# A change to a kernel

A Trainium2 kernel in raw Bass. Each change is traced through the code before it is run; then its result is given, and at the end why.

## The inputs

From the reference program:

~~~python
kernel_name = 'mk_xattn_seq_d1_seqx_r4_4a12cb'
~~~

The reference program's inputs, by name, type and shape:

~~~text
x: float32 [4, 512, 320]
ctx_2048: float32 [4, 512, 512]
fside_Bx4x4_0: float32 [4, 4, 4]
L0_xattn_w_q: float32 [320, 320]
L0_xattn_w_k: float32 [512, 320]
L0_xattn_w_v: float32 [512, 320]
L0_xattn_w_k_ip: float32 [512, 320]
L0_xattn_w_v_ip: float32 [512, 320]
L0_xattn_w_out: float32 [320, 320]
L0_xattn_b_out: float32 [320]
~~~

## The kernel

This version passes the check below. Parts that the changes do not touch are left out, as marked.

~~~python
import concourse.bass as bass
from concourse import mybir
from contextlib import ExitStack
def cross_attention_kernel(
    nc: bass.Bass,
    x: bass.AP,
    x_t: bass.AP,
    ctx_t: bass.AP,
    ctx_ip_t: bass.AP,
    bbox: bass.AP,
    w_q: bass.AP,
    w_k: bass.AP,
    w_v: bass.AP,
    w_k_ip: bass.AP,
    w_v_ip: bass.AP,
    w_out: bass.AP,
    b_out: bass.AP,
    grid: bass.AP,
    eye: bass.AP,
    out: bass.AP,
):
    fp32 = mybir.dt.float32
    f32r = mybir.dt.float32r
    ALU = mybir.AluOpType
    ACT = mybir.ActivationFunctionType
    AX = mybir.AxisListType
    B, S, D = x.shape
    C = ctx_t.shape[1]
    H, DH, NIP = 20, D // 20, 8
    T = ctx_t.shape[2] - NIP
    NEG = -10000.0
    GH = 4
    NG = H // GH
    NT = 4
    QT, KT = S // NT, T // NT
    HT = 128 // DH
    NC = C // 128
    TILES = [(t, min(128, D - 128 * t)) for t in range((D + 127) // 128)]
    ND = len(TILES)
    PARTS = 2
    PAIRS = [(0, 0), (0, 1), (1, 0)]
    SR = DH * len(PAIRS)
    HALF = 64
    RUN, AGAIN = (1, 0), (0, 2)
    FILLS = 2 * 2 * 2
    STEPS, SLOTS = NG * NT, GH
    UNITS = STEPS * SLOTS
    LEAD = 6
    WIDE = STEPS - LEAD + 1
    SCALE = float(DH) ** -0.5
    MIDDLE = [
        [("q", 0, 2)],
        [("q", 0, 1), ("k", 0, 1)],
        [("mt", 1, 1), ("k", 0, 2)],
        [("k", 0, 1), ("q", 1, 1)],
        [("q", 1, 2)],
        [("k", 1, 2)],
        [("mt", 2, 1), ("k", 1, 2)],
        [("pt", 0, 1), ("qk", 2, 2)],
        [("pt", 1, 1), ("qk", 2, 2)],
        [("oip", 0, 1), ("oip", 1, 1)],
        [("mt", 3, 1), ("oip", 2, 1), ("v", 0, 1)],
        [("v", 0, 3)],
        [("f", 0, 3), ("f", 1, 1)],
        [("f", 1, 2), ("v", 1, 2)],
        [("mt", 4, 1), ("v", 1, 2), ("v", 2, 1)],
        [("v", 2, 3), ("v", 3, 1)],
        [("v", 3, 3)],
        [("f", 2, 3), ("ipk", 0, 1)],
        [("mt", 0, 1), ("ipk", 1, 1)],
        [("f", 3, 3), ("ipt", 0, 1), ("ipt", 1, 1)],
    ]
    FIRST = [
        [("kip", 0, 1)],
        [("vip", 0, 4)],
        [("mt", 1, 1), ("ipk_first", 0, 1)],
        [("ipk_first", 1, 1), ("q", 0, 1)],
        [("q", 0, 2)],
        [("k", 0, 2)],
        [("mt", 2, 1), ("k", 0, 2)],
        [("ipt_first", 0, 1), ("ipt_first", 1, 1)],
        [("q", 1, 2)],
        [("q", 1, 1), ("k", 1, 1)],
        [("mt", 3, 1), ("k", 1, 2)],
        [("k", 1, 1), ("qk", 2, 1)],
        [("qk", 2, 2)],
        [("qk", 2, 1), ("v", 0, 2)],
        [("mt", 4, 1), ("v", 0, 2), ("v", 1, 1)],
        [("v", 1, 3)],
        [("v", 2, 3)],
        [("v", 2, 1), ("v", 3, 3)],
        [("mt", 0, 1), ("v", 3, 1), ("ipk", 0, 1), ("ipk", 1, 1)],
        [("ipt", 0, 1), ("ipt", 1, 1)],
    ]
    FINAL = [
        [], [], [("mt", 1, 1)], [],
        [("pt", 0, 1)],
        [("pt", 1, 1)],
        [("mt", 2, 1), ("oip", 0, 1)],
        [("oip", 1, 1)],
        [("oip", 2, 1)],
        [("f", 0, 3)],
        [("mt", 3, 1)],
        [("f", 1, 3)],
        [],
        [("f", 2, 3)],
        [("mt", 4, 1)],
        [("f", 3, 3)],
        [("pt_last", 0, 1)],
        [("den", NG - 2, 1), ("num", NG - 2, 1)],
        [("pt_last", 1, 1)],
        [],
    ]
    PIECES = {"q": ND, "k": NC, "qk": NC, "v": NC, "f": ND, "vip": NC}
    BEFORE_MX = [("q", 0), ("k", 0), ("q", 1), ("k", 1), ("qk", 2)]
    AHEAD = [[("v", 0, 4), ("v", 1, 4), ("v", 2, 2)]]
    WITH_MX = [[("v", 2, 1)], [("v", 2, 1)], [("v", 3, 1)], [("v", 3, 1)], [("v", 3, 1)], [("v", 3, 1)],
               [], [], [("mt", 0, 1)], [], [], []]
    WARM_UP = 6
    PROJ = [("q", 0), ("k", 0), ("q", 1), ("k", 1), ("qk", 2)]
    NP = len(PROJ)
    STORES = [1] * (NP - 1) + [2]
    def steps_of(b):
        return FIRST if b == 0 else FINAL if b == B - 1 else MIDDLE
    def pieces_of(steps):
        begun, found = {}, []
        for step in steps:
            found.append([])
            for kind, i, n in step:
                for _ in range(n):
                    c = begun.get((kind, i), 0)
                    begun[kind, i] = c + 1
                    found[-1].append(((kind, i), c))
        return found
    def is_end(task, c):
        return c == PIECES.get(task[0], 1) - 1
    def ends_of(b):
        found = {}
        for s, step in enumerate(pieces_of(steps_of(b))):
            for n, (task, c) in enumerate(step):
                if is_end(task, c):
                    late = n == len(step) - 1 and s < STEPS - 1
                    found.setdefault((s + 1, 1) if late else (s, SLOTS - 1), []).append(task)
        return found
    def batch_of(task, b):
        if task[0] == "kip":
            return 0
        if task[0] in ("q", "k", "qk", "v", "ipk", "ipt") or task == ("mt", 0):
            return b + 1
        return b - 1 if task[0] in ("pt", "oip", "f") else b
    PRO, EPI = "prologue", "epilogue"
    TURN = {}
    def take_turns():
        order = [(PRO, (task, c)) for task in BEFORE_MX for c in range(PIECES.get(task[0], 1))]
        order += [(PRO, piece) for step in pieces_of(AHEAD + WITH_MX) for piece in step]
        for b in range(B):
            order += [(b, piece) for step in pieces_of(steps_of(b)) for piece in step]
        order += [(EPI, (("oip", t), 0)) for t in range(ND)]
        held, used, since, ended = [None] * NW, [0] * NW, [-3, -2, -1], 0
        for n, (phase, (task, c)) in enumerate(order):
            if c == 0:
                bank = min((k for k in range(NW) if held[k] is None), key=lambda k: since[k])
                held[bank] = task
                TURN[phase, task] = [bank, used[bank], None]
                used[bank] += 1
            bank = TURN[phase, task][0]
            if is_end(task, c):
                ended += 1
                held[bank], since[bank] = None, n
                TURN[phase, task][2] = ended
    NW = 3
    take_turns()
    def done(phase, task):
        return TURN[phase, task][2]
    def made_in(b):
        return PRO if b == 0 else b - 1
    def phase_of_mt(n):
        b, g = n // NG, n % NG
        return (made_in(b), ("mt", 0)) if g == 0 else (b, ("mt", g))
    ctx = ExitStack()
    with ctx:
        def sb(name, shape, dt=fp32):
            return ctx.enter_context(nc.sbuf_tensor(name, shape, dt))
        def pb(name):
            return ctx.enter_context(nc.psum_tensor(name, [128, 512], fp32))
        def sem(name):
            return ctx.enter_context(nc.semaphore(name))
        wqd = sb("wqd", [128, ND, D])
        wkd = sb("wkd", [128, NC, D])
        wv = sb("wv", [128, NC, D])
        wo = sb("wo", [128, ND, D])
        wip = sb("wip", [128, NC, D])
        bias = sb("bias", [128, D])
        idf = sb("idf", [128, 128])
        pick = sb("pick", [128, 2, GH * DH])
# ... lines 196 to 204 left out
        P = sb("P", [KT, 2, GH, S])
# ... lines 206 to 217 left out
        kipp = sb("kipp", [128, PARTS, ND, B * NIP])
        kipb = sb("kipb", [128, ND, PARTS, B, 2 * HT * NIP])
        own = sb("own", [128, 2, HT])
        ipk = sb("ipk", [128, 2, S])
        vips = sb("vips", [B * NIP, D])
        vblocks = sb("vblocks", [128, B, ND, 128])
        vb = sb("vb", [128, ND, 128])
        ips = sb("ips", [128, NT, H * NIP])
        ipp = sb("ipp", [128, NT, H * NIP])
        ipmax = sb("ipmax", [128, NT * H])
        ipden = sb("ipden", [128, NT * H])
        pT = sb("pT", [128, 2, S])
        boxes = sb("boxes", [128, B, 4, 4])
        gxy = sb("gxy", [128, NT, 2])
        compared = sb("compared", [128, 4, B * NT * 4])
        anyin = sb("anyin", [128, B * NT])
        mask = sb("mask", [128, B, NT, NIP])
        parts_d = nc.dram_tensor("parts_scratch", [NP, PARTS * 128, S], fp32, kind="Internal").ap()
        vip_d = nc.dram_tensor("vip_scratch", [B * NIP, D], fp32, kind="Internal").ap()
        den_d = nc.dram_tensor("den_scratch", [NG, GH, S], fp32, kind="Internal").ap()
        st_bank = [pb(f"st_bank{i}") for i in range(2)]
        mx_bank = [pb(f"mx_bank{i}") for i in range(2)]
        pv_bank = pb("pv_bank")
        work = [pb(f"work{i}") for i in range(NW)]
        wide_bank = st_bank + mx_bank
        tail_bank = mx_bank + st_bank
        x_in, c_in, xres_in = sem("x_in"), sem("c_in"), sem("xres_in")
        wq_in, wk_in, wv_in, wo_in = sem("wq_in"), sem("wk_in"), sem("wv_in"), sem("wo_in")
        wip_in, eye_in, box_in, cip_in, bias_in = (sem("wip_in"), sem("eye_in"), sem("box_in"),
                                                   sem("cip_in"), sem("bias_in"))
        wq_dims, wk_dims, wip_dims = sem("wq_dims"), sem("wk_dims"), sem("wip_dims")
        zeroed_v, zeroed_p = sem("zeroed_v"), sem("zeroed_p")
        work_done = sem("work_done")
        work_free = [sem(f"work_free{i}") for i in range(NW)]
        first_part = [sem(f"first_part{i}") for i in range(NP)]
        parts_out = [sem(f"parts_out{i}") for i in range(NP)]
        stacked = [sem(f"stacked{t}") for t in range(ND)]
        values_made = sem("values_made")
        mx_done, mx_read = sem("mx_done"), sem("mx_read")
        m_rows = sem("m_rows")
        st_done, exp_done, pv_done = sem("st_done"), sem("exp_done"), sem("pv_done")
        og_made = sem("og_made")
        placed = [sem(f"placed{g}") for g in range(NG)]
        den_placed = [sem(f"den_placed{t}") for t in range(ND)]
        den_in = [sem("den_in_even"), sem("den_in_odd")]
        den_inv, den_out, normed = sem("den_inv"), sem("den_out"), sem("normed")
        own_made, kip_first, kip_parts, kip_made = sem("own_made"), sem("kip_first"), sem("kip_parts"), sem("kip_made")
        vip_out, vblocks_in, vb_made = sem("vip_out"), sem("vblocks_in"), sem("vb_made")
        box_step, mask_made = sem("box_step"), sem("mask_made")
# ... lines 267 to 275 left out
        def drained(phase, task):
            bank, uses, _ = TURN[phase, task]
            return work_free[bank], uses + 1
        def bank_of(phase, task):
            return work[TURN[phase, task][0]]
        def columns_by_dim(weights, ordered, t, odd):
            rows = TILES[t][1]
            n = rows // DH // 2
            at = slice(128 * t, 128 * t + rows)
            nch = ordered.shape[1]
            return (ordered[:, :, at].rearrange("p c (d two h) -> p two c d h", d=DH, h=n)[:, odd],
                    weights[:, 0:nch, at].rearrange("p c (h two d) -> p two c d h", two=2, d=DH)[:, odd])
        def scratch_of(kind, t):
            rows = TILES[t][1]
            if rows == 128:
                return parts_d[2 * t + kind], rows
            return parts_d[NP - 1, kind * PARTS * rows:(kind + 1) * PARTS * rows], rows
        def stores_of(i):
            for kind, t in ([(i % 2, i // 2)] if i < NP - 1 else [(0, ND - 1), (1, ND - 1)]):
                scratch, rows = scratch_of(kind, t)
                r = 0 if rows == 128 else kind * rows
                yield scratch[0:PARTS * rows].rearrange("(i r) s -> r i s", i=PARTS), parts[r:r + rows, i]
        def halves_of(kind, t):
            scratch, rows = scratch_of(kind, t)
            stack, width = (qst, S) if kind == 0 else (kst, T)
            pairs_of_heads = slice(t * HT // 2, (t * HT + rows // DH) // 2)
            for odd in range(2):
                source = scratch[0:PARTS * rows].rearrange("(r two h) s -> two r h s", two=2, h=rows // DH // 2)[odd]
                for slot, n in ((RUN[kind], PARTS), (AGAIN[kind], 1)):
                    at = odd * HALF + slot * DH
                    yield stack[at:at + n * DH, pairs_of_heads, :], source[0:n * DH, :, 0:width]
        @block.sync
        def _(sp):
            def load_x(b):
                for t, rows in TILES:
                    sp.dma_start(xT[0:rows, t, :], x_t[b, 128 * t:128 * t + rows]).then_inc(x_in, 16)
            def load_ctx(b):
                sp.dma_start(cT[:, :, :], ctx_t[b].rearrange("(c p) n -> p c n", p=128)).then_inc(c_in, 16)
            def store_parts(i, b):
                sp.wait_ge(*drained(made_in(b), PROJ[i]))
                if b > 0:
                    sp.wait_ge(stacked[i // 2], 16 * FILLS * b)
                for scratch, source in stores_of(i):
                    sp.dma_start(scratch, source).then_inc(parts_out[i], 16)
            def fill_stack(kind, t, b, units_done):
                tile = 2 * t + kind if t < ND - 1 else NP - 1
                sp.wait_ge(parts_out[tile], 16 * STORES[tile] * (b + 1))
                if units_done is None:
                    sp.wait_ge(zeroed_p, 2)
                else:
                    sp.wait_ge(st_done, units_done)
                for stack, source in halves_of(kind, t):
                    sp.dma_start(stack, source).then_inc(stacked[t], 16)
            def fill_stacks(t, b, units_done):
                fill_stack(0, t, b, units_done)
                fill_stack(1, t, b, units_done)
            def place_den(b, g):
                n = NG * b + g
                sp.wait_ge(og_made, n + 1)
                if n >= 2:
                    sp.wait_ge(den_out, 16 * (n - 1))
                sp.dma_start(denc[:, n % 2, :], og[DH:128:2 * DH, n % 2, :].rearrange("j (r w) -> j r w", r=128 // GH)).then_inc(den_in[n % 2], 16)
            def place_num(b, g):
                n = NG * b + g
                t, r = g // 2, (g % 2) * GH * DH
                if b > 0 and (b, ("oip", t)) in TURN:
                    sp.wait_ge(*drained(b, ("oip", t)))
                for j in range(GH):
                    sp.dma_start(num[r + j * DH:r + (j + 1) * DH, t, :], og[2 * DH * j:2 * DH * j + DH, n % 2, :]).then_inc(placed[g], 16)
            def load_residual(b):
                if b > 0:
                    sp.wait_ge(stored, 16 * NT * b)
                sp.dma_start(xres[:, :, :], x[b].rearrange("(n p) d -> p n d", p=QT)).then_inc(xres_in, 16)
            def store_output(b, i):
                sp.wait_ge(*drained(b + 1, ("f", i)))
                sp.dma_start(out[b, i * QT:(i + 1) * QT], ob[:, i]).then_inc(stored, 16)
            def store_ip_values():
                sp.wait_ge(*drained(0, ("vip", 0)))
                sp.dma_start(vip_d, vips[:, :]).then_inc(vip_out, 16)
            def lay_blocks(heads):
                sp.wait_ge(vip_out, 16)
                sp.wait_ge(zeroed_p, 3)
                for h in heads:
                    t, r = h // HT, h % (2 * HT) * NIP
                    sp.dma_start(vblocks[r:r + NIP, :, t, h % HT * DH:(h % HT + 1) * DH],
                                 vip_d.rearrange("(b k) c -> k b c", k=NIP)[:, :, h * DH:(h + 1) * DH]).then_inc(vblocks_in, 16)
            def place_last_group(b):
                n = NG * b + NG - 1
                place_den(b, NG - 1)
                for j in range(GH):
                    sp.dma_start(num[j * DH:(j + 1) * DH, ND - 1, :], og[2 * DH * j:2 * DH * j + DH, n % 2, :]).then_inc(placed[NG - 1], 16)
# ... lines 367 to 372 left out
            store_parts(0, 0)
            fill_stack(0, 0, 0, None)
            sp.wait_ge(stacked[0], 16 * FILLS)
            store_parts(2, 0)
# ... lines 377 to 413 left out
            for b in range(1, B - 1):
# ... lines 415 to 431 left out
                store_output(b - 1, 1)
                fill_stacks(1, b + 1, UNITS * b + 16 * SLOTS)
                place_den(b, 3)
                place_num(b, 3)
# ... lines 436 to 441 left out
            b = B - 1
            fill_stacks(2, b, UNITS * b)
            place_last_group(b - 1)
            place_den(b, 0)
# ... lines 446 to 462 left out
        def _(pe):
            def wait_drained(phase, tasks):
                for bank in range(NW):
                    counts = [drained(phase, task)[1] for task in tasks if TURN[phase, task][0] == bank]
                    if counts:
                        pe.wait_ge(work_free[bank], max(counts))
            def piece(which, c, b, phase):
                kind, i = which
                at, uses, _ = TURN[phase, which]
                bank = work[at]
                ends = is_end(which, c)
                if c == 0 and uses > 0:
                    pe.wait_ge(work_free[at], uses)
                if kind == "q":
                    if i == 0 and c == 0:
                        pe.wait_ge(x_in, 16 * ND * (b + 1))
                    last = nc.tensor.matmul(bank[:, :], wqd[:, c, 128 * i:128 * (i + 1)],
                                            xT[:, c, :], start=(c == 0), stop=ends)
                elif kind == "k":
                    if i == 0 and c == 0:
                        pe.wait_ge(c_in, 16 * (b + 1))
                    last = nc.tensor.matmul(bank[:, :], wkd[:, c, 128 * i:128 * (i + 1)],
                                            cT[:, c, :], start=(c == 0), stop=ends)
                elif kind == "qk":
                    if c < ND:
                        nc.tensor.matmul(bank[0:64, :], wqd[:, c, 128 * i:D], xT[:, c, :],
                                         start=(c == 0), stop=(c == ND - 1))
                    last = nc.tensor.matmul(bank[64:128, :], wkd[:, c, 128 * i:D], cT[:, c, :],
                                            start=(c == 0), stop=ends)
                elif kind == "v":
                    last = nc.tensor.matmul(bank[0:KT, 0:D], cT[:, c, i * KT:(i + 1) * KT], wv[:, c, :],
                                            start=(c == 0), stop=ends)
                elif kind == "mt":
                    n = NG * b + i
                    pe.wait_ge(mx_read, SLOTS * NT * (n + 1))
                    last = nc.tensor.transpose(bank[0:GH * NT, 0:128], mrow[:, n % 2, :], idf[:, :])
                elif kind in ("ipk", "ipk_first"):
                    if kind == "ipk_first" and i == 0:
                        pe.wait_ge(kip_made, PARTS * ND)
                    wait_drained(made_in(b), [("q", 0), ("q", 1)] if i == 0 else [("qk", 2)])
                    tiles = (0, 1) if i == 0 else (2,)
                    for m, (pq, pk) in enumerate(PAIRS):
                        for t in tiles:
                            rows = TILES[t][1]
                            cols = 128 if rows == 128 else rows // DH * NIP
                            last = nc.tensor.matmul(bank[0:cols, :], kipb[0:rows, t, pk, b, 0:cols].bitcast(f32r),
                                                    parts[0:rows, 2 * t, pq, :].bitcast(f32r),
                                                    start=(m == 0 and t == tiles[0]),
                                                    stop=(m == len(PAIRS) - 1 and t == tiles[-1]))
                elif kind in ("ipt", "ipt_first"):
                    wait_drained(phase, [(kind.replace("ipt", "ipk"), j) for j in range(2)])
                    for n in (2 * i, 2 * i + 1):
                        at = n % 2 * H * NIP
                        nc.tensor.transpose(bank[:, at:at + 128], ipk[:, 0, n * QT:(n + 1) * QT], idf[:, :])
                        last = nc.tensor.transpose(bank[:, at + 128:at + H * NIP], ipk[0:H * NIP - 128, 1, n * QT:(n + 1) * QT],
                                                   idf[0:H * NIP - 128, 0:H * NIP - 128])
                elif kind in ("pt", "pt_last"):
                    pe.wait_ge(ip_probs, b + 1)
                    cols = min(128, H * NIP - 128 * i)
                    for n in range(NT):
                        last = nc.tensor.transpose(bank[0:cols, n * QT:(n + 1) * QT],
                                                   ipp[:, n, 128 * i:128 * i + cols], idf[:, :])
                elif kind == "oip":
                    if i == 0:
                        if phase == EPI:
                            wait_drained(B - 1, [("pt_last", 0), ("pt_last", 1)])
                        else:
                            wait_drained(phase, [("pt", 0), ("pt", 1)])
                        pe.wait_ge(vb_made, b + 1)
                    last = nc.tensor.matmul(bank[0:TILES[i][1], :], vb[:, i, 0:TILES[i][1]], pT[:, i // 2, :],
                                            start=True, stop=True)
                elif kind == "f":
                    if i == 0 and c == 0:
                        pe.wait_ge(wo_in, 16 * ND)
                        wait_drained(phase, [("oip", t) for t in range(ND)])
                    last = nc.tensor.matmul(bank[:, 0:D], oT[:, c, i * QT:(i + 1) * QT], wo[:, c, :],
                                            start=(c == 0), stop=ends)
                elif kind in ("den", "num"):
                    n = NG * b + i
                    pe.wait_ge(og_made, n + 1)
                    pe.wait_ge(pick_made, 1)
                    last = nc.tensor.matmul(bank[64:64 + GH * DH, :], pick[:, 1 if kind == "den" else 0, :],
                                            og[:, n % 2, :], start=True, stop=True)
                elif kind == "kip":
                    pe.wait_ge(cip_in, 16)
                    pe.wait_ge(wip_dims, 2 * ND)
                    for t, rows in TILES:
                        for cc in range(NC):
                            last = nc.tensor.matmul(bank[0:rows, t * B * NIP:(t + 1) * B * NIP],
                                                    wipd[:, cc, 128 * t:128 * t + rows], cipT[:, cc, :],
                                                    start=(cc == 0), stop=(cc == NC - 1))
                elif kind == "vip":
                    if c == 0:
                        pe.wait_ge(wip_in, 32)
                    last = nc.tensor.matmul(bank[0:B * NIP, 0:D], cipT[:, c, :], wip[:, c, :],
                                            start=(c == 0), stop=ends)
                if ends:
                    last.then_inc(work_done, 1)
            def st(b, s, j, wide, first_wide):
                g, kt = s // NT, s % NT
                h = g * GH + j
                i = UNITS * b + s * SLOTS + j
                if kt == 0 and j == 0:
                    pe.wait_ge(m_rows, 16 * (NG * b + g + 1))
                if first_wide and j >= 2:
                    pe.wait_ge(mx_read, UNITS * (b + 1))
                elif wide and not first_wide:
                    pe.wait_ge(exp_done, i - 3)
                elif i >= 2:
                    pe.wait_ge(exp_done, i - 1)
                bank = wide_bank[j] if wide else st_bank[j % 2]
                at = j % 2 * HALF
                nc.tensor.matmul(bank[0:KT, :], kst[at:at + SR + 1, h // 2, kt * KT:(kt + 1) * KT].bitcast(f32r),
                                 qst[at:at + SR + 1, h // 2, :].bitcast(f32r),
                                 start=True, stop=True).then_inc(st_done, 1)
            def mx(b, u, j):
                g, n = u // NT, u % NT
                h = g * GH + (j ^ 1)
                i = UNITS * b + u * SLOTS + j
                if n == 0 and j == 0 and g % 2 == 0:
                    pe.wait_ge(stacked[g // 2], 16 * FILLS * (b + 1))
                if i >= 2:
                    pe.wait_ge(mx_read, i - 1)
                at = h % 2 * HALF
                nc.tensor.matmul(mx_bank[j % 2][:, 0:T], qst[at:at + SR, h // 2, n * QT:(n + 1) * QT].bitcast(f32r),
                                 kst[at:at + SR, h // 2, :].bitcast(f32r),
                                 start=True, stop=True).then_inc(mx_done, 1)
            def pv(b, s):
                g, kt = s // NT, s % NT
                if kt == 0:
                    pe.wait_ge(values_made, NG * b + g + 1)
                    if NG * b + g > 0:
                        pe.wait_ge(og_made, NG * b + g)
                pe.wait_ge(exp_done, UNITS * b + (s + 1) * SLOTS)
                for j in range(GH):
                    last = nc.tensor.matmul(pv_bank[32 * j:32 * (j + 1), :], vaug[:, kt, g * GH + j, :],
                                            P[:, s % 2, j, :], start=(kt == 0), stop=(kt == NT - 1))
                last.then_inc(pv_done, 1)
            def before(b, s):
                if s > 0:
                    pv(b, s - 1)
                elif b > 0:
                    pv(b - 1, STEPS - 1)
            def iteration(b):
                has_next = b < B - 1
                pieces = pieces_of(steps_of(b))
                for s in range(STEPS):
                    wide = not has_next and s >= WIDE
                    u = s + LEAD
                    for first in range(0, SLOTS, 2):
                        for j in (first, first + 1):
                            st(b, s, j, wide, wide and s == WIDE)
                            if u < STEPS:
                                mx(b, u, j)
                            elif has_next:
                                mx(b + 1, u - STEPS, j)
                        if first == (2 if wide else 0):
                            before(b, s)
                            early = 2 if pieces[s] and pieces[s][0][0][0] == "mt" else 1
                            for which, c in pieces[s][:early]:
                                piece(which, c, batch_of(which, b), b)
                    for which, c in pieces[s][early:]:
                        piece(which, c, batch_of(which, b), b)
            pe.wait_ge(zeroed_v, 1)
            for _ in range(WARM_UP):
                nc.tensor.matmul(work[2][:, :], pT[:, 1, 0:128], pT[:, 1, :], start=True, stop=True)
            pe.wait_ge(zeroed_v, 5)
            for which in BEFORE_MX:
                if which[0] in ("q", "qk"):
                    pe.wait_ge(wq_dims, 2 * (which[1] + 1))
                if which[0] in ("k", "qk"):
                    pe.wait_ge(wk_dims, 2 * (which[1] + 1))
                for c in range(PIECES[which[0]]):
                    piece(which, c, 0, PRO)
            pe.wait_ge(wv_in, 16)
            for which, c in pieces_of(AHEAD)[0]:
                piece(which, c, 0, PRO)
            for p, pieces in enumerate(pieces_of(AHEAD + WITH_MX)[1:]):
                for j in (p % 2 * 2, p % 2 * 2 + 1):
                    mx(0, p // 2, j)
                for which, c in pieces:
                    piece(which, c, 0, PRO)
            for b in range(B):
                iteration(b)
            piece(("oip", 0), 0, B - 1, EPI)
            pv(B - 1, STEPS - 1)
            piece(("oip", 1), 0, B - 1, EPI)
            pe.wait_ge(og_made, NG * B)
            pe.wait_ge(pick_made, 1)
            nc.tensor.matmul(pv_bank[0:GH * DH, :], pick[:, 1, :], og[:, (NG * B - 1) % 2, :],
                             start=True, stop=True).then_inc(picked, 1)
            piece(("oip", 2), 0, B - 1, EPI)
            wait_drained(EPI, [("oip", 0)])
            nc.tensor.matmul(bank_of(EPI, ("oip", 0))[0:GH * DH, :], pick[:, 0, :], og[:, (NG * B - 1) % 2, :],
                             start=True, stop=True).then_inc(picked, 1)
            pe.wait_ge(mx_read, UNITS * B)
            pe.wait_ge(exp_done, UNITS * B)
            def tail_project(i, t):
                return nc.tensor.matmul(tail_bank[i][:, 0:D], oT[:, t, i * QT:(i + 1) * QT], wo[:, t, :],
                                        start=(t == 0), stop=(t == ND - 1))
            for i in range(NT):
                tail_project(i, 0)
            wait_drained(EPI, [("oip", 1)])
            for i in range(NT):
                tail_project(i, 1)
# ... lines 668 to 670 left out
        def _(act):
            def copy_out(dst, src, phase, which):
                nc.scalar.activation(dst, src, ACT.Copy).then_inc(drained(phase, which)[0], 1)
            def task(which, b, phase):
                kind, i = which
                if kind in ("oip", "f", "den", "num", "pt_last"):
                    return
                bank = bank_of(phase, which)
                act.wait_ge(work_done, done(phase, which))
                if which in PROJ:
# ... lines 681 to 683 left out
                    nc.scalar.activation(parts[:, n, 0, :].bitcast(f32r), bank[:, :], ACT.Copy).then_inc(first_part[n], 1)
                elif kind == "v":
                    if i == 0 and b > 0:
                        act.wait_ge(values_made, NG * b)
                    copy_out(vst[:, i, :], bank[0:KT, 0:D], phase, which)
                elif kind == "mt":
                    n = NG * b + i
                    if n > 0:
                        act.wait_ge(m_rows, 16 * n)
                    copy_out(mT[:, :].bitcast(f32r), bank[0:GH * NT, 0:128], phase, which)
                    put_maxima(i, phase, which)
                elif kind in ("ipk", "ipk_first"):
                    if b > 0:
                        earlier = (0, ("ipt_first", 1)) if b == 1 else (b - 2, ("ipt", 1))
                        act.wait_ge(work_done, done(*earlier))
                    rows = 128 if i == 0 else H * NIP - 128
                    nc.scalar.activation(ipk[0:rows, i, :], bank[0:rows, :], ACT.Copy,
                                         scale=SCALE).then_inc(drained(phase, which)[0], 1)
                elif kind in ("ipt", "ipt_first"):
                    if b > 0:
                        act.wait_ge(ip_masked, b)
                    copy_out(ips[:, 2 * i:2 * i + 2, :], bank[:, 0:2 * H * NIP].rearrange("p (n c) -> p n c", n=2), phase, which)
                elif kind == "pt":
                    cols = min(128, H * NIP - 128 * i)
                    copy_out(pT[0:cols, i, :], bank[0:cols, :], phase, which)
                elif kind == "kip":
                    w = B * NIP
                    nc.scalar.activation(kipf[:, 0:2, :], bank[:, 0:2 * w].rearrange("p (t m) -> p t m", t=2),
# ... lines 712 to 716 left out
                    nc.scalar.activation(kipp[0:64, 0, 2, :].bitcast(f32r), kipf[0:64, 2, :], ACT.Copy).then_inc(kip_first, 1)
                elif kind == "vip":
                    copy_out(vips[:, :], bank[0:B * NIP, 0:D], phase, which)
            def put_maxima(g, phase, which):
                act.wait_ge(*drained(phase, which))
                act.dma_start(qst[SR:128:HALF, g * GH // 2:(g + 1) * GH // 2, :].rearrange("o h s -> o (h s)"),
                              mT[:, :]).then_inc(m_rows, 16)
            def exp(b, s, j, wide):
                i = UNITS * b + s * SLOTS + j
                act.wait_ge(st_done, i + 1)
                step = STEPS * b + s
                if j == 0 and step >= 2:
                    act.wait_ge(pv_done, step - 1)
                bank = wide_bank[j] if wide else st_bank[j % 2]
                nc.scalar.activation(P[:, s % 2, j, :], bank[0:KT, :], ACT.Exp,
                                     scale=SCALE).then_inc(exp_done, 1)
            def take_output(b, g):
                n = NG * b + g
                act.wait_ge(pv_done, NT * (n + 1))
                if n >= 2:
                    earlier = n - 2
                    act.wait_ge(den_in[earlier % 2], 16 * (earlier // 2 + 1))
                    act.wait_ge(placed[earlier % NG], 16 * GH * (earlier // NG + 1))
                nc.scalar.activation(og[:, n % 2, :], pv_bank[:, :], ACT.Copy).then_inc(og_made, 1)
            def iteration(b):
                has_next = b < B - 1
                tasks = ends_of(b)
                for s in range(STEPS):
                    wide = not has_next and s >= WIDE
                    for j in range(SLOTS):
                        exp(b, s, j, wide)
                        if j == (3 if wide else 1) and s % NT == 0:
                            if s > 0:
                                take_output(b, s // NT - 1)
                            elif b > 0:
                                take_output(b - 1, NG - 1)
                        for which in tasks.get((s, j), []):
                            task(which, batch_of(which, b), b)
                        if (s, j) == (12, 0):
                            act.wait_ge(ip_shifted, b + 1)
                            nc.scalar.activation(ipp[:, :, :], ipp[:, :, :], ACT.Exp).then_inc(ip_exp, 1)
                if not has_next:
                    take_output(b, NG - 1)
            act.dma_start(wk[:, :, :], w_k.rearrange("(c p) d -> p c d", p=128)).then_inc(wk_in, 16)
            act.dma_start(boxes[:, :, :, :].rearrange("p b m c -> p (b m c)"),
                          bbox.rearrange("b m c -> (b m c)").unsqueeze(0).broadcast_to([128, B * 16])).then_inc(box_in, 16)
            act.dma_start(gxy[:, :, :], grid.rearrange("(n p) c -> p n c", p=QT)).then_inc(box_in, 16)
            act.wait_ge(wq_in, 32)
            act.wait_ge(zeroed_v, 5)
            for t in range(ND):
                for odd in range(2):
                    ordered, natural = columns_by_dim(wq, wqd, t, odd)
                    nc.scalar.activation(ordered, natural, ACT.Copy).then_inc(wq_dims, 1)
            tasks = BEFORE_MX + [which for step in pieces_of(AHEAD + WITH_MX) for which, c in step if is_end(which, c)]
            for which in tasks:
                task(which, 0, PRO)
# ... lines 773 to 784 left out
        def _(dve):
            def task(which, b, phase):
                kind, i = which
                if kind not in ("q", "k", "qk", "oip", "f", "den", "num", "pt_last"):
                    return
                bank = bank_of(phase, which)
                free = drained(phase, which)[0]
                if which in PROJ:
                    p = PROJ.index(which)
                    dve.wait_ge(first_part[p], b + 1)
                    nc.vector.tensor_tensor(parts[:, p, 1, :].bitcast(f32r), bank[:, :], parts[:, p, 0, :],
                                            ALU.subtract).then_inc(free, 1)
                    return
                dve.wait_ge(work_done, done(phase, which))
                if kind == "oip":
                    rows = TILES[i][1]
                    dve.wait_ge(normed, ND * b + i + 1)
                    nc.vector.tensor_tensor(oT[0:rows, i, :], bank[0:rows, :], num[0:rows, i, :],
                                            ALU.add).then_inc(free, 1)
                elif kind == "f":
                    if i == 0:
                        dve.wait_ge(res_made, b + 1)
                    nc.vector.tensor_tensor(ob[:, i, :], bank[:, 0:D], xres[:, i, :], ALU.add).then_inc(free, 1)
                elif kind == "pt_last":
                    cols = min(128, H * NIP - 128 * i)
                    nc.vector.tensor_copy(pT[0:cols, i, :], bank[0:cols, :]).then_inc(free, 1)
                elif kind == "den":
                    nc.vector.reciprocal(tail_inv[64:128, :], bank[64:128, :]).then_inc(free, 1)
                elif kind == "num":
                    dve.wait_ge(*drained(phase, ("den", i)))
                    nc.vector.tensor_tensor(num[64:128, i // 2, :], bank[64:128, :], tail_inv[64:128, :],
                                            ALU.mult).then_inc(free, 1)
            def row_max(b, u, j):
                n = u % NT
                group = NG * b + u // NT
                i = UNITS * b + u * SLOTS + j
                if n == 0 and j == 0 and group >= 2:
                    dve.wait_ge(work_done, done(*phase_of_mt(group - 2)))
                dve.wait_ge(mx_done, i + 1)
                head = j ^ 1
                at = (head % 2 * 2 + head // 2) * NT + n
                nc.vector.tensor_reduce(mrow[:, group % 2, at:at + 1].bitcast(f32r), mx_bank[j % 2][:, 0:T],
                                        axis=AX.X, op=ALU.max).then_inc(mx_read, 1)
            def lay_values(b, g):
                if g == 0:
                    for i in range(NT):
                        dve.wait_ge(*drained(made_in(b), ("v", i)))
                if b == 0:
                    dve.wait_ge(zeroed_p, 4)
                else:
                    dve.wait_ge(pv_done, STEPS * (b - 1) + NT * (g + 1))
                nc.vector.tensor_copy(
                    vaug[:, :, g * GH:(g + 1) * GH, 0:DH],
                    vst[:, :, g * GH * DH:(g + 1) * GH * DH].rearrange("p n (h d) -> p n h d", d=DH)).then_inc(values_made, 1)
            def invert_den(b, g):
                n = NG * b + g
                dve.wait_ge(den_in[n % 2], 16 * (n // 2 + 1))
                nc.vector.reciprocal(denc[:, n % 2, :], denc[:, n % 2, :]).then_inc(den_inv, 1)
            def finish_image_keys():
                dve.wait_ge(kip_first, 3)
                nc.vector.tensor_tensor(kipp[:, 1, 0:2, :].bitcast(f32r), kipf[:, 0:2, :], kipp[:, 0, 0:2, :],
                                        ALU.subtract).then_inc(kip_parts, 1)
                nc.vector.tensor_tensor(kipp[0:64, 1, 2, :].bitcast(f32r), kipf[0:64, 2, :], kipp[0:64, 0, 2, :],
                                        ALU.subtract).then_inc(kip_parts, 1)
            def spread_image_keys():
                dve.wait_ge(kip_parts, 2)
                dve.wait_ge(own_made, 2)
                dve.wait_ge(zeroed_p, 6)
                for t, rows in TILES:
                    n, at = rows // DH, 64 * (t % 2)
                    whose = own[0:rows, 0 if rows == 128 else 1, 0:n].unsqueeze(1).unsqueeze(3).broadcast_to([rows, B, n, NIP])
                    for i in range(PARTS):
                        nc.vector.tensor_tensor(
                            kipb[0:rows, t, i, :, at:at + n * NIP].rearrange("p b (h k) -> p b h k", k=NIP).bitcast(f32r),
                            kipp[0:rows, i, t, :].rearrange("p (b k) -> p b k", k=NIP).unsqueeze(2).broadcast_to([rows, B, n, NIP]),
                            whose, ALU.mult).then_inc(kip_made, 1)
            LAY = [{(19, j): j for j in range(NG - 1)}, {(17, 0): 0, (17, 2): 1, (18, 2): 2, (19, 0): 3}]
            def iteration(b):
                has_last, has_next = b > 0, b < B - 1
                tasks = ends_of(b)
                for s in range(STEPS):
                    for j in range(SLOTS):
                        u = s + LEAD
                        if u < STEPS:
                            row_max(b, u, j)
                        elif has_next:
                            row_max(b + 1, u - STEPS, j)
                        for which in tasks.get((s, j), []):
                            task(which, batch_of(which, b), b)
                        if (s, j) == (1, 2) and not has_last:
                            finish_image_keys()
                        if (s, j) == (1, 3) and not has_last:
                            spread_image_keys()
                        if (s, j) == (1, 0) and has_last:
                            lay_values(b, NG - 1)
                        if has_next and (s, j) in LAY[has_last]:
                            lay_values(b + 1, LAY[has_last][s, j])
                        if (s, j) == (2, 0) and has_last:
                            invert_den(b - 1, NG - 1)
                        if (s % NT, j) == (2, 0) and s > 2 and (has_next or s < 18):
# ... lines 885 to 924 left out
            nc.vector.tensor_scalar(mask_rows[:, :, 0:4], anyin[:, :].unsqueeze(2).broadcast_to([128, B * NT, 4]),
                                    NEG, None, ALU.mult).then_inc(mask_made, 1)
            dve.wait_ge(eye_in, 16)
            nc.vector.tensor_copy(pick[:, :, :].rearrange("p c (j d) -> p c j d", j=GH),
# ... lines 929 to 945 left out
            def tail_invert(i):
                q = slice(i * QT, (i + 1) * QT)
                nc.vector.reciprocal(tail_inv[0:rows, q], den_bank[0:rows, q]).then_inc(tail_inverted, 1)
            def tail_heads(i):
                q = slice(i * QT, (i + 1) * QT)
                dve.wait_ge(tail_inverted, i + 1)
                nc.vector.tensor_tensor(tail_num[0:rows, q], num_bank[0:rows, q], tail_inv[0:rows, q],
                                        ALU.mult).then_inc(tail_normed, 1)
                dve.wait_ge(tail_normed, i + 1)
                nc.vector.tensor_tensor(oT[0:rows, ND - 1, q], bank_of(EPI, ("oip", ND - 1))[0:rows, q],
                                        tail_num[0:rows, q], ALU.add).then_inc(tail_made, 1)
            def tail_output(i):
                dve.wait_ge(tail_f, i + 1)
                nc.vector.tensor_tensor(ob[:, i, :], tail_bank[i][:, 0:D], xres[:, i, :], ALU.add).then_inc(tail_ob, 1)
# ... lines 960 to 964 left out
            dve.wait_ge(picked, 2)
            dve.wait_ge(work_done, done(EPI, ("oip", ND - 1)))
            tail_heads(0)
            tail_invert(1)
# ... lines 969 to 979 left out
        def _(pool):
            def spread_den(b, g):
                n = NG * b + g
                t, r = g // 2, (g % 2) * GH * DH
                pool.wait_ge(den_inv, n + 1)
                pool.dma_start(den_d[g].rearrange("j (r w) -> j r w", r=128 // GH), denc[:, n % 2, :]).then_inc(den_out, 16)
                pool.wait_ge(den_out, 16 * (n + 1))
                if b > 0:
                    pool.wait_ge(normed, ND * (b - 1) + t + 1)
                pool.dma_start(den[r:r + GH * DH, t, :],
                               den_d[g].unsqueeze(1).broadcast_to([GH, DH, S])).then_inc(den_placed[t], 16)
            def normalise(b, t):
                rows = TILES[t][1]
                groups = range(2 * t, min(2 * t + 2, NG))
                for g in groups:
                    pool.wait_ge(placed[g], 16 * GH * (b + 1))
                pool.wait_ge(den_placed[t], 16 * len(groups) * (b + 1))
                nc.gpsimd.tensor_tensor(out=num[0:rows, t], in0=num[0:rows, t], in1=den[0:rows, t],
                                        op=ALU.mult).then_inc(normed, 1)
            def add_bias(b):
                pool.wait_ge(xres_in, 16 * (b + 1))
                nc.gpsimd.tensor_tensor(out=xres[:, :, :], in0=xres[:, :, :],
                                        in1=bias[:, :].unsqueeze(1).broadcast_to([128, NT, D]),
                                        op=ALU.add).then_inc(res_made, 1)
            heads = ipp[:, :, :].rearrange("p n (h k) -> p (n h) k", k=NIP)
            def mask_scores(b):
                for i in range(2):
                    pool.wait_ge(*(drained(0, ("ipt_first", i)) if b == 0 else drained(b - 1, ("ipt", i))))
                if b > 0:
                    pool.wait_ge(work_done, done(b, ("pt", 1)))
                for n in range(NT):
                    last = nc.gpsimd.tensor_tensor(
                        out=ipp[:, n].rearrange("p (h k) -> p h k", k=NIP),
                        in0=ips[:, n].rearrange("p (h k) -> p h k", k=NIP),
                        in1=mask[:, b, n, :].unsqueeze(1).broadcast_to([128, H, NIP]), op=ALU.add)
                last.then_inc(ip_masked, 1)
            def shift(b):
                pool.wait_ge(ip_max, b + 1)
                nc.gpsimd.tensor_tensor(out=heads, in0=heads, in1=ipmax[:, :].unsqueeze(2).broadcast_to([128, NT * H, NIP]),
                                        op=ALU.subtract).then_inc(ip_shifted, 1)
            def probabilities(b):
                pool.wait_ge(ip_inv, b + 1)
                nc.gpsimd.tensor_tensor(out=heads, in0=heads, in1=ipden[:, :].unsqueeze(2).broadcast_to([128, NT * H, NIP]),
                                        op=ALU.mult).then_inc(ip_probs, 1)
            def lay_ip_values(b):
                if b == 0:
                    pool.wait_ge(vblocks_in, 16 * H)
                else:
                    pool.wait_ge(work_done, done(b, ("oip", 2)))
                nc.gpsimd.tensor_copy(vb[:, :, :], vblocks[:, b, :, :]).then_inc(vb_made, 1)
            def iteration(b):
# ... lines 1031 to 1074 left out
_INS = ['fside_Bx4x4_0', 'L0_xattn_w_q', 'L0_xattn_w_k', 'L0_xattn_w_v',
        'L0_xattn_w_k_ip', 'L0_xattn_w_v_ip', 'L0_xattn_w_out', 'L0_xattn_b_out']
def kernel(**inputs):
# ... lines 1078 to 1083 left out
    def give(name, a):
        arrays[name] = a
        args.append(nc.dram_tensor(name, a.shape, _mybir.dt.from_np(a.dtype), kind="ExternalInput").ap())
# ... lines 1087 to 1096 left out
    def line(n):
        c = _np.arange(n, dtype=_np.float32) * (_np.float32(1) / _np.float32(n - 1))
        c[-1] = 1
        return c
# ... lines 1101 to 1105 left out
    args.append(nc.dram_tensor("out_0_dram", shape, _mybir.dt.float32, kind="ExternalOutput").ap())
# ... lines 1107 to 1110 left out
~~~

## The check

Each version is built for the chip and then run in the instruction-level simulator with its race detector on. The run must end, and the outputs must be finite and agree with the reference within bounds. A version can fail by a data race, a semaphore race, a deadlock, NaN or inf, wrong values, a read of memory that it has not written, or a refusal by the build. The simulator fills memory that was never written with NaN and refuses most reads of bytes that still belong to an earlier tile. The race detector takes semaphore waits and drains, with what follows from them, as order. Queue order serves between TensorE's matmuls and transposes, except in the row-tile case below; on another engine it does not order a compute instruction's write after an earlier compute instruction's read, whatever the distance. It also counts as data races, when nothing orders them, two engines on one PSUM bank and 32-partition quadrant, reads included; two matmuls from different row tiles of one tiling mode into one bank and quadrant; and two Pool instructions in which different Q7 cores both read or both write the same 16 partitions, the cores being counted from each operand's start partition. A wait on an engine's compute instruction covers its earlier compute instructions. Most reads of SBUF or PSUM bytes last written under another tensor's name are refused, padding included.

## Change 1, to the kernel above

~~~diff
--- before.py
+++ after.py
@@ -46,7 +46,6 @@
     STEPS, SLOTS = NG * NT, GH
     UNITS = STEPS * SLOTS
     LEAD = 6
-    WIDE = STEPS - LEAD + 1
     SCALE = float(DH) ** -0.5
     MIDDLE = [
         [("q", 0, 2)],
@@ -93,19 +92,19 @@
         [("ipt", 0, 1), ("ipt", 1, 1)],
     ]
     FINAL = [
-        [], [], [("mt", 1, 1)], [],
-        [("pt", 0, 1)],
-        [("pt", 1, 1)],
-        [("mt", 2, 1), ("oip", 0, 1)],
+        [], [("pt", 0, 1)], [("mt", 1, 1)], [("pt", 1, 1)],
+        [("oip", 0, 1)],
         [("oip", 1, 1)],
+        [("mt", 2, 1)],
         [("oip", 2, 1)],
-        [("f", 0, 3)],
-        [("mt", 3, 1)],
-        [("f", 1, 3)],
-        [],
-        [("f", 2, 3)],
-        [("mt", 4, 1)],
-        [("f", 3, 3)],
+        [("f", 0, 1)],
+        [("f", 0, 2)],
+        [("mt", 3, 1), ("f", 1, 1)],
+        [("f", 1, 2)],
+        [("f", 2, 1)],
+        [("f", 2, 2)],
+        [("mt", 4, 1), ("f", 3, 1)],
+        [("f", 3, 2)],
         [("pt_last", 0, 1)],
         [("den", NG - 2, 1), ("num", NG - 2, 1)],
         [("pt_last", 1, 1)],
@@ -159,7 +158,10 @@
         held, used, since, ended = [None] * NW, [0] * NW, [-3, -2, -1], 0
         for n, (phase, (task, c)) in enumerate(order):
             if c == 0:
-                bank = min((k for k in range(NW) if held[k] is None), key=lambda k: since[k])
+                free = range(1 if phase == B - 1 else NW)
+                if phase == B - 1 and not LENT:
+                    LENT.extend(used)
+                bank = min((k for k in free if held[k] is None), key=lambda k: since[k])
                 held[bank] = task
                 TURN[phase, task] = [bank, used[bank], None]
                 used[bank] += 1
@@ -168,7 +170,7 @@
                 ended += 1
                 held[bank], since[bank] = None, n
                 TURN[phase, task][2] = ended
-    NW = 3
+    NW, LENT = 3, []
     take_turns()
     def done(phase, task):
         return TURN[phase, task][2]
@@ -239,7 +241,7 @@
         mx_bank = [pb(f"mx_bank{i}") for i in range(2)]
         pv_bank = pb("pv_bank")
         work = [pb(f"work{i}") for i in range(NW)]
-        wide_bank = st_bank + mx_bank
+        wide_bank = st_bank + work[1:]
         tail_bank = mx_bank + st_bank
         x_in, c_in, xres_in = sem("x_in"), sem("c_in"), sem("xres_in")
         wq_in, wk_in, wv_in, wo_in = sem("wq_in"), sem("wk_in"), sem("wv_in"), sem("wo_in")
@@ -558,15 +560,15 @@
                                             start=(c == 0), stop=ends)
                 if ends:
                     last.then_inc(work_done, 1)
-            def st(b, s, j, wide, first_wide):
+            def st(b, s, j, wide):
                 g, kt = s // NT, s % NT
                 h = g * GH + j
                 i = UNITS * b + s * SLOTS + j
                 if kt == 0 and j == 0:
                     pe.wait_ge(m_rows, 16 * (NG * b + g + 1))
-                if first_wide and j >= 2:
-                    pe.wait_ge(mx_read, UNITS * (b + 1))
-                elif wide and not first_wide:
+                if wide and s == 0 and j >= 2:
+                    pe.wait_ge(work_free[j - 1], LENT[j - 1])
+                elif wide and s > 0:
                     pe.wait_ge(exp_done, i - 3)
                 elif i >= 2:
                     pe.wait_ge(exp_done, i - 1)
@@ -607,18 +609,19 @@
                 has_next = b < B - 1
                 pieces = pieces_of(steps_of(b))
                 for s in range(STEPS):
-                    wide = not has_next and s >= WIDE
                     u = s + LEAD
                     for first in range(0, SLOTS, 2):
                         for j in (first, first + 1):
-                            st(b, s, j, wide, wide and s == WIDE)
+                            st(b, s, j, not has_next)
                             if u < STEPS:
                                 mx(b, u, j)
                             elif has_next:
                                 mx(b + 1, u - STEPS, j)
-                        if first == (2 if wide else 0):
+                        if first == 0:
                             before(b, s)
                             early = 2 if pieces[s] and pieces[s][0][0][0] == "mt" else 1
+                            if not has_next:
+                                early = 0
                             for which, c in pieces[s][:early]:
                                 piece(which, c, batch_of(which, b), b)
                     for which, c in pieces[s][early:]:
@@ -742,10 +745,9 @@
                 has_next = b < B - 1
                 tasks = ends_of(b)
                 for s in range(STEPS):
-                    wide = not has_next and s >= WIDE
                     for j in range(SLOTS):
-                        exp(b, s, j, wide)
-                        if j == (3 if wide else 1) and s % NT == 0:
+                        exp(b, s, j, not has_next)
+                        if j == 1 and s % NT == 0:
                             if s > 0:
                                 take_output(b, s // NT - 1)
                             elif b > 0:
~~~

### Trace

1. Hunks in diff order.
 - `WIDE` removed.
 - `FINAL` reordered: `pt` moves to steps 1 and 3, `oip` to 4, 5 and 7, `f` to 8-15 in pieces of one and two.
 - `take_turns`: tasks of phase B-1 may take bank 0 only; `LENT` stores the `used` counts at that moment.
 - `NW, LENT = 3, []`.
 - `wide_bank = st_bank + work[1:]` replaces `st_bank + mx_bank`; slots 2 and 3 become `work[1]` and `work[2]`.
 - `st`: the last batch is wide from s=0; slots 2 and 3 at s=0 wait on `work_free[j-1]` for `LENT[j-1]`; later steps wait on `exp_done >= i-3`.
 - PE `iteration`: `before` runs after the first pair; `early = 0` in the last batch.
 - ACT `iteration`: always wide in the last batch; `take_output` at j == 1.

2. Is `LENT` defined and filled in time? `NW, LENT = 3, []` precedes `take_turns()`. At the first c == 0 of phase B-1, `LENT.extend(used)` runs before any `used[bank] += 1` of that phase, so `LENT` holds the uses of each bank through phase B-2. `"epilogue" == B - 1` is false, so the epilogue again chooses from `range(NW)`. No printed line still uses `WIDE`; parts of `iteration` and `kernel` are left out.

3. Does bank 0 suffice for `FINAL`? Each task must end before the next begins.
 - `pt0` s1, `mt1` s2, `pt1` s3, `oip0` s4, `oip1` s5, `mt2` s6, `oip2` s7: one piece each.
 - `f0` s8 (c=0), s9 (c=1,2, ends, ND = 3). s10: `mt3` ends, then `f1` c=0; s11 ends it. `f2` s12-13. s14: `mt4`, then `f3`; s15 ends it. `pt_last0` s16, `den` and `num` s17, `pt_last1` s18.
 The bank is never held twice, so `min` always finds index 0.

4. Can the single bank deadlock PE? At the end of step 10, `f1` c=0 waits for `mt3` to be drained. `mt3` is not last in its step, so `ends_of` puts it at (10,3); ACT gets there after `exp(10,3)`, whose `st` precedes the pieces since `early = 0`. At the end of step 3, `pt1` waits for `mt1`, which is late, at (3,1); `exp(3,0)` and `exp(3,1)` have their `st` issued. At step 17 `num` waits for `den`, which DVE drains at (17,3). At step 6, `mt2` waits for `oip1`, at (6,1) on DVE; the `row_max(b,12,0)` and `row_max(b,12,1)` ahead of it have their `mx` already issued in step 6. DVE's `oip` waits on `normed`, fed by the den chain of batch B-2, whose last `invert_den` is at (2,0). No cycle shows in the printed lines.

5. The start of the last batch: is `work[1]` drained when slot 2 first writes it? `pe.wait_ge(work_free[j - 1], LENT[j - 1])`: for j=2 this is `work_free[1] >= LENT[1]`, all earlier uses. Their draining tasks end by (19,3) of iteration B-2 on ACT or DVE, before either engine meets anything in B-1. `take_output(B-2, NG-1)` at (0,1) waits on `pv_done`; `pv(B-2, 19)` is issued after `st(0,0)` and `st(0,1)`, before `st(0,2)`. This closes.

6. Steady state: a middle trip at s=5, j=2. `exp_done >= i-3` means units 0..i-4 are done, and unit i-4 is s=4, j=2, the same bank. The last unit, s=19, j=3, waits for s=18, j=3 likewise. Closed for `st` against `st`. No phase B-1 piece uses banks 1 or 2, by `range(1 if phase == B - 1 else NW)`.

7. Who uses banks 1 and 2 after the last batch? The epilogue allocates `oip0`, `oip1`, `oip2` with all three banks free. `since[0]` is the index of `pt_last1`, the newest entry of the order. Banks 1 and 2 last ended in phase B-2 or earlier, so `min` on `since` gives `oip0` one of banks 1 and 2, `oip1` the other, and `oip2` bank 0.

8. Is `oip0`'s write ordered after the last exponentials? The lines:
 - `piece(("oip", 0), 0, B - 1, EPI)` comes directly after `iteration(B-1)`.
 - Its waits: `pe.wait_ge(work_free[at], uses)`, with `uses` equal to `LENT[at]`, met already at s=0; `wait_drained(B - 1, [("pt_last", 0), ("pt_last", 1)])`; `pe.wait_ge(vb_made, b + 1)`.
 - Then `matmul(bank[0:128, :], vb..., pT..., start=True)` overwrites the whole bank.
 - The bank's content is the score of `st(B-1, 19, 2)` or `st(B-1, 19, 3)`, read by `exp(B-1, 19, j)` on ACT from `wide_bank[j][0:KT, :]`.
 The exponentials do not increment `work_free`; they increment `exp_done`. The wait that covers step 19, `exp_done >= UNITS*b + 20*SLOTS`, is in `pv(B - 1, STEPS - 1)`, the line after this piece.

9. Could another wait bring the order indirectly? `st(19,3)` waits `exp_done >= i-3`, units up to 18,3. `before(b,19)` is `pv(18)`, also step 18 only. `pt_last1` is drained by DVE at (19,1), or (18,3) at the earliest; DVE's task waits on `work_done`, which comes from PE's step 18, and the last batch has no `row_max` left there. `vb_made` for B comes from Pool after `done(B-1, ("oip", 2))`, around step 7. None of these follows ACT's step 19 units. So nothing orders PE's `oip0` write after ACT's `exp(19,2)` or `exp(19,3)` read; before this change slots 2 and 3 were in `mx_bank`, which `oip0` never touches.

10. Is the clash also one of banks? Both touch one bank in the same partitions, 0 to KT-1. The Trainium skill's PSUM page states that a TensorE write and a ScalarE read on the same bank and quadrant at once collide, with wrong reads. The race detector takes only semaphore order across engines, so it holds on any schedule.

11. Remaining places. `oip1` comes after `pv`, which has waited for all exponentials. `oip2` is in bank 0 behind its `work_free[0]` count. The `num` matmul in `oip0`'s bank follows `wait_drained(EPI, [("oip", 0)])`. `tail_project` follows `exp_done >= UNITS * B`. `pT` writes by `pt_last` follow DVE's earlier `oip` waits. These close.

12. Forecast: the build and the earlier batches should go through; the first fault met is at the end of the last batch, where the epilogue's first `oip` matmul overwrites a lent work bank while ACT may still be reading scores from it. Wrong attention weights could follow, but the unordered pair is there on every schedule, so a data race is the expected report.

Verdict before the run: it fails with a data race (chance of passing: 5 in 100).

### Result

The version failed with a data race.

~~~text
PsumBankConflict: PSUM bank conflict (core 0): Activation READ(work1) and the earlier PE WRITE(work1) both use PSUM bank 6, partitions 0-31, and nothing orders them: the earlier instruction is PE instruction #1294 and engine Activation is only synchronized with PE instructions through #1292.
Prior Instruction I-2765 :  PE Matmult wait:S[vb_made]>=4 out=[dt.float32@work1_set:[[512, 128], [1, 512]]] in=[dt.float32@pT_set:[[1024, 128], [1, 512]], dt.float32@vb_set:[[384, 128], [1, 128]]] start_tensor_calc=True stop_tensor_calc=True tile_size=(128, 128) tile_position=(0, 0)  update:S[work_done]++1
Current Instruction I-3869 : ACT Activation wait:S[st_done]>=319 out=[dt.float32@P_set+3072:[[4096, 126], [1, 512]]] in=[dt.float32@work1_set:[[512, 126], [1, 512]], 0, 0.25, 0] func=ActivationFunctionType.Exp  update:S[exp_done]++1
~~~

## Trying a fix

Step 8 names this fault. The PE `Matmult` waiting on `vb_made` >= 4 is the epilogue's `oip0` in `work1`; the Activation waiting on `st_done` >= 319 is `exp(3, 19, 2)`, unit 318. `oip0` must follow the `exp_done` wait inside `pv`; exchanging the two calls supplies it.

~~~diff
--- before.py
+++ after.py
@@ -648,6 +648,6 @@
             for b in range(B):
                 iteration(b)
+            pv(B - 1, STEPS - 1)
             piece(("oip", 0), 0, B - 1, EPI)
-            pv(B - 1, STEPS - 1)
             piece(("oip", 1), 0, B - 1, EPI)
             pe.wait_ge(og_made, NG * B)
~~~

`pv` waits for `exp_done` >= 320, so both lent banks have been read before `oip0` writes. Those exponentials and `pv` need nothing from `oip0`, and the order of `work_done` increments stays, so no deadlock is expected. `oip1` and `oip2` stay behind that wait, and `tail_project` keeps its waits on `mx_read` and `exp_done`. The left-out tail lines, which the first run may not have reached, are the remaining risk. Chance of passing: 90 in 100.

The patched version passed the check.

The patched version was not run on a chip. The patch cures the fault and keeps the lent banks. "`oip0` must follow the `exp_done` wait" holds only while `oip0` stays in a lent bank: giving it bank 0, already free behind its `pt_last` waits, should also do by the printed waits. The swap gives up the overlap of `oip0` with the last exponentials.

## Why change 1 failed

The deciding rule, that two engines on one PSUM bank and quadrant, reads included, need an order from semaphore waits or drains, is the check's. `work_free` counts the drains of the allocator's own tasks, so it cannot see lent scores. Before the change, `tail_project` was the next writer of those slots' banks, behind `exp_done >= UNITS * B`. A chip is exposed too (not run): the `start=True` matmul can also overwrite scores not yet read.

The trace in hindsight. The forecast was right, by the real cause. Steps 7 to 9 decided it: `oip0` lands in bank 1 or 2, ahead of PE's first wait on step 19's exponentials. The result settles which: `work1`, so slot 2.

Step 9 is false in a detail: "or (18,3) at the earliest". `pt_last` 1 is the only piece of step 18, so `n == len(step) - 1 and s < STEPS - 1` makes it late and DVE drains it at (19,1) only. The conclusion stands, since that task still waits on no step-19 exponential.

Step 10's "only semaphore order across engines" is too narrow, since the check also takes drains as order; no drain stands between these two accesses in the printed lines.

Steps 4 and 9 rested partly on left-out engine loops; the message confirms step 9's missing order. The patched version passed, so no second fault showed.

To carry over. When a change lends a bank from an allocator to another user, check the first allocation in each lent bank after the loan: its free count covers only the allocator's own uses, so see whether some wait or drain, directly or through other engines, orders the new write after the borrower's last read.
